# A change to a kernel

A Trainium2 kernel in raw Bass. Each change is traced through the code before it is run; then its result is given, and at the end why.

## The inputs

From the reference program:

~~~python
kernel_name = 'mk_seq_postln_d2_jaxref_r8_462d90'
~~~

The reference program's inputs, by name, type and shape:

~~~text
L0_attn_x: float32 [4, 1024, 128]
L0_attn_gamma: float32 [128]
L0_attn_w_q: float32 [128, 1024]
L0_attn_w_kv: float32 [128, 2048]
L0_attn_null_kv: float32 [16, 4, 64]
L0_attn_q_scale: float32 [64]
L0_attn_k_scale: float32 [64]
L0_attn_w_out: float32 [1024, 128]
L0_ffn_router_w: float32 [8, 128]
L0_ffn_gate_w: float32 [8, 352, 128]
L0_ffn_up_w: float32 [8, 352, 128]
L0_ffn_down_w: float32 [8, 128, 352]
L1_attn_q_weight: float32 [128, 16, 8]
L1_attn_v_weight: float32 [128, 16, 8]
L1_attn_out_w: float32 [128, 128]
L1_attn_out_b: float32 [128]
L1_ffn_gate_w: float32 [128, 16]
L1_ffn_gate_b: float32 [16]
L1_ffn_shared_wg: float32 [128, 64]
L1_ffn_shared_wu: float32 [128, 64]
L1_ffn_shared_wd: float32 [64, 128]
L1_ffn_experts_wg: float32 [16, 128, 64]
L1_ffn_experts_wu: float32 [16, 128, 64]
L1_ffn_experts_wd: float32 [16, 64, 128]
~~~

## The kernel

This version passes the check below. Parts that the changes do not touch are left out, as marked.

~~~python
from contextlib import ExitStack
import numpy as np
import concourse.bass as bass
from concourse import mybir
F32 = mybir.dt.float32
BF16 = mybir.dt.bfloat16
I32 = mybir.dt.int32
U32 = mybir.dt.uint32
ALU = mybir.AluOpType
ACT = mybir.ActivationFunctionType
AX = mybir.AxisListType
P = 128
# ... lines 13 to 16 left out
HG = 4
NG = H // HG
TURNS = NB * NG
KW = HG * DH
NKEY = SEQ + NNULL
NKT = (NKEY + P - 1) // P
# ... lines 23 to 42 left out
TAB = HG * NKT + TT * HG
# ... lines 44 to 46 left out
def constants():
# ... lines 48 to 54 left out
    for g in range(NG):
        h = slice(g * HG, g * HG + HG)
# ... lines 57 to 78 left out
    return {
# ... lines 80 to 83 left out
        "c_gk": bits(gk.reshape(P, NKEY)), "c_edge": bits(edge), "c_selr": bits(selr.reshape(6 * HG, 4, P)),
# ... lines 85 to 87 left out
def build(nc, a, out):
    ctx = ExitStack()
    with ctx:
        def sb(name, shape, dt=F32, scope=ctx):
            return scope.enter_context(nc.sbuf_tensor(name, shape, dt))
# ... lines 93 to 98 left out
        half = sb("half", [P, 2, 64])
# ... lines 100 to 108 left out
        class Norm:
# ... lines 110 to 120 left out
            def vector_stats(self, dve, src, n):
# ... lines 122 to 125 left out
                hold(dve)
# ... lines 127 to 130 left out
                nc.vector.tensor_scalar(self.vareps[:, self.slot(n)], self.mv[:, self.slot(n), :, 1], EPS, None, ALU.add).then_inc(self.var, 1)
            def vector_shift(self, n):
                nc.vector.tensor_scalar(self.minus[:], self.mv[:, 0, :, 0], -1.0, None, ALU.mult).then_inc(self.neg, 1)
            def pool_shift(self, pool, n):
                pool.wait_ge(self.var, n + 1)
                nc.gpsimd.tensor_tensor(self.rstd[:, 0], self.vareps[:, 0], half[:, 0, 0:NB], ALU.pow).then_inc(self.root, 1)
                pool.wait_ge(self.root, n + 1)
                hold(pool)
                pool.wait_ge(self.neg, n - self.since + 1)
                hold(pool)
                nc.gpsimd.tensor_tensor(self.shift[:], self.minus[:], self.rstd[:, 0], ALU.mult).then_inc(self.moved, 1)
# ... lines 142 to 147 left out
            def vector_apply(self, dve, src, dst, n):
                dve.wait_ge(self.root, n + 1)
                for b in range(NB):
                    last = nc.vector.tensor_scalar(dst[:, b, :], src[:, b, :], self.mv[:, self.slot(n), b, 0:1],
                                                   self.rstd[:, self.slot(n), b:b + 1], ALU.subtract, ALU.mult)
# ... lines 153 to 156 left out
            def pool(self, pool, n):
                pool.wait_ge(self.var, n + 1)
                nc.gpsimd.tensor_tensor(self.rstd[:, self.slot(n)], self.vareps[:, self.slot(n)], half[:, 0, 0:NB], ALU.pow).then_inc(self.root, 1)
# ... lines 160 to 168 left out
        with ExitStack() as sc:
            def s1(name):
                spent.append(nc.alloc_semaphore(name))
                return spent[-1]
            wt = sb("wts", [P, 2, 3 * KW], F32, sc)
            wo = sb("wo", [P, 2, 2, D], F32, sc)
            tabs = sb("tabs", [P, NG, TAB], F32, sc)
            GK = sb("GK", [P, NKEY], BF16, sc)
            E = sb("E", [P, TT, 2, 2, DH], BF16, sc)
            selr = sb("selr", [6 * HG, 4, P], BF16, sc)
            nvt = sb("nvt", [NNULL, NG, KW], F32, sc)
            nkT = sb("nkT", [P, 2 * NG, NNULL], F32, sc)
            scl = sb("scl", [P, 3], F32, sc)
            sums = sb("sums", [P, 2, 32], F32, sc)
            ones = sb("ones", [P, 32], F32, sc)
            rows_n = sb("rows_n", [P, 512], F32, sc)
            rows_d = sb("rows_d", [P, 512], F32, sc)
            w1qt = sb("w1qt", [P, D], F32, sc)
            w1v = sb("w1v", [P, D], F32, sc)
            w1m = sb("w1m", [P, D], F32, sc)
            blk = sb("blk", [P, D], F32, sc)
            nks = sb("nks", [H * NNULL, 2, DH], F32, sc)
            nk2 = sb("nk2", [H * NNULL, 2, DH], F32, sc)
            nkss = sb("nkss", [H * NNULL, 2], F32, sc)
            gam = sb("gam", [P, 1], F32, sc)
            xnt = nc.dram_tensor("xnt", (P, NB, TT, P), F32).ap()
            xnst = sb("xnst", [P, 2, NB, P], F32, sc)
            xT = sb("xT", [P, 2, NKEY], F32, sc)
            keyb = sb("keyb", [P, 2, HG * NKT], F32, sc)
            raw = sb("qkraw", [P, 2, 4, 512], F32, sc)
            sq = sb("sq", [P, 4, 512], F32, sc)
# ... lines 200 to 205 stand in the diff
            RT = sb("RT", [6 * HG, SEQ], BF16, sc)
            GQ = sb("GQ", [P, 2, 2, SEQ], BF16, sc)
            QT = sb("QT", [P, 2, 2, SEQ], F32, sc)
            KT = sb("KT", [P, 2, 2, NKEY], F32, sc)
            V = sb("V", [P, 2, NKT, KW], F32, sc)
            Psum = sb("Psum", [P, 2, 2, SEQ], F32, sc)
            Pr = [sb(f"P{i}", [P, 2, NQ[i + 1]], F32, sc) for i in range(4)]
            OT = sb("OT", [P, 2, SEQ], F32, sc)
            rden = sb("rden", [P, 2, 4, 4], F32, sc)
            part = sb("part", [P, 2, 2, 4, D], F32, sc)
            S = [ps(f"S{i}", [P, SEQ], F32, sc) for i in range(2)]
            O = ps("O", [P, SEQ], F32, sc)
            W = [ps(f"W{i}", [P, 512], F32, sc) for i in range(2)]
            ld_x, ld_w, ld_c, ld_f = [s1(f"ld_x{b}") for b in range(NB)], s1("ld_w"), s1("ld_c"), s1("ld_f")
            ld_xw, ld_wo = [s1(f"ld_xw{i}") for i in range(2)], [s1(f"ld_wo{i}") for i in range(2)]
            consts = s1("consts")
            scale_ok, null_ss, null_rn, null_k, null_t, null_te = (
                s1("scale_ok"), s1("null_ss"), s1("null_rn"), s1("null_k"), s1("null_t"), s1("null_te"))
            st_xn, xnt_mm, xnt_ok, ld_rows = [s1(f"st_xn{i}") for i in range(2)], s1("xnt_mm"), s1("xnt_ok"), s1("ld_rows")
            g_mm, g_ok, m_mm, m_ok = s1("g_mm"), s1("g_ok"), s1("m_mm"), s1("m_ok")
            prep_mm, prep_ev = s1("prep_mm"), [s1(f"prep_ev{i}") for i in range(2)]
# ... lines 227 to 232 stand in the diff
            PAST_OUT, PAST_ADD, PAST_SUM = 12, 16, 2
            def probs(p, jt):
                return Psum[:, p] if jt == 0 else Pr[(jt - 1) % 4][:]
            AT = {"P00": "0b", "P01": "0b", "P02": "1b", "P03": "2a", "N0": "3b", "T0": "4b", "V3": "4b", "P10": "5a", "P11": "5b",
                  "P12": "6a", "P13": "6b", "V0": "7a", "V1": "8a", "N1": "8b", "T1": "9b", "V2": "9b", "E0": "10b",
                  "R0": "11a", "S00": "12b", "S01": "12b", "S02": "13b", "S03": "13b", "E1": "14b",
                  "R1": "15a", "S10": "16a", "S11": "16b", "S12": "18a", "S13": "18a"}
            BANK = dict(zip(AT, (0, 1, 1, 0, 0, 0, 1, 1, 0, 1, 0, 1, 0, 1, 0, 1, 1, 0, 0, 1, 0, 1, 1, 0, 1, 0, 0, 1)))
            PREP = tuple(AT)
            PROJ = (("P00", "P01", "P02", "P03"), ("P10", "P11", "P12", "P13"))
            NORMS, TURNED, EDGE, ROOTS = ("N0", "N1"), ("T0", "T1"), ("E0", "E1"), ("R0", "R1")
            VALS = ("V0", "V1", "V2", "V3")
            SPREAD = (("S00", "S01", "S02", "S03"), ("S10", "S11", "S12", "S13"))
            PAIR_BEFORE = {"P03": (1, 1), "N0": (1, 2), "T0": (1, 3), "V3": (1, 3), "R0": (0, 1), "S00": (0, 2), "S01": (0, 2),
                           "S02": (0, 3), "S03": (0, 3)}
            PREP_BEFORE = (("T1", "E0", ("R0", None), ("S00", "S01")), ("P00", "P02", ("P03", None), ("N0", None)))
            def prepared(n, k):
                return len(PREP) * n + PREP.index(k) + 1
            def emptied(n, k):
                same = [j for j in PREP if BANK[j] == BANK[k]]
                return len(same) * n + same.index(k) + 1
            def formed(t, p, j):
                return PAST_OUT + 12 * t + 6 * p + j + 1
# ... lines 256 to 264 stand in the diff
            def bcast(ap, shape):
                return ap.broadcast_to(shape)
            block = sc.enter_context(nc.Block())
            @block.sync
            def _(sp):
                def load_batch(b):
                    sp.dma_start(X[:, :, b, :], a["x"][:, :, b, :]).then_inc(ld_x[b], 16)
                def load_rows(b):
                    sp.dma_start(xT[:, b % 2, NNULL:NKEY].rearrange("p (c n) -> p c n", n=P), xnt[:, b]).then_inc(ld_rows, 16)
                def load_weights(n, r):
                    sp.dma_start(wt[:, r, :], a["w_qkv"][:, bass.ds(n % NG, 1), :].rearrange("p a n -> p (a n)")).then_inc(ld_xw[r], 16)
                def load_out(n, r):
                    sp.dma_start(wo[:, r], a["w_out"][:, bass.ds((n % NG) * 2, 2), :]).then_inc(ld_wo[r], 16)
                def clear(t):
                    sp.dma_start(xg.rearrange("(t p r) d -> p t r d", t=TURNS, p=P)[:, bass.ds(t, 1)].rearrange("p t r d -> p (t r) d"),
                                 zero[:].unsqueeze(1).broadcast_to([P, ZR, D])).then_inc(st_z, 16)
                    sp.dma_start(yg.rearrange("(t p r) d -> p t r d", t=TURNS, p=P)[:, bass.ds(t, 1)].rearrange("p t r d -> p (t r) d"),
                                 zero[:].unsqueeze(1).broadcast_to([P, ZR, D])).then_inc(st_zy, 16)
                load_batch(0)
                sp.dma_start(idf[:], a["c_idf"]).then_inc(ld_f, 16)
                sp.dma_start(gam[:], a["gamma"]).then_inc(ld_f, 16)
                load_weights(0, 0)
                sp.dma_start(scl[:, 0:1], a["q_scale"]).then_inc(ld_c, 16)
                sp.dma_start(scl[:, 1:2], a["k_scale"]).then_inc(ld_c, 16)
                sp.dma_start(sums[:], a["c_pair"]).then_inc(ld_c, 16)
                sp.dma_start(nks[:, 0, :], a["null_k"]).then_inc(ld_c, 16)
                sp.dma_start(nvt[:], a["null_v"]).then_inc(ld_c, 16)
                load_batch(1)
                for dst, src in ((idb, "c_idb"), (tabs, "c_tab"), (selr, "c_selr"), (rank, "c_rank"), (GK, "c_gk"), (E, "c_edge")):
# ... lines 294 to 321 left out
            def _(pe):
                pe.sem_inc(pv, STEPS)
                pe.sem_inc(out_mm, PAST_OUT)
                def free_for_prep(n, k, alone):
                    bank = BANK[k]
# ... lines 327 to 332 left out
                    before = [j for j in PREP[:PREP.index(k)] if BANK[j] == bank]
                    if before:
                        pe.wait_ge(prep_ev[bank], emptied(n, before[-1]))
                    elif not isinstance(n, int) or n:
                        pe.wait_ge(prep_ev[bank], emptied(n - 1, SPREAD[1][2 + bank]))
                def project(n, r, lap, c, j, alone):
# ... lines 339 to 347 left out
                    nc.tensor.matmul(W[BANK[k]][:], wt[:, r, at:at + P], xT[:, n // NG % 2, NNULL + 512 * c:NNULL + 512 * c + 512],
                                     start=True, stop=True).then_inc(prep_mm, 1)
                def norms(n, c, alone):
# ... lines 351 to 353 left out
                    for j in range(4):
                        last = nc.tensor.matmul(W[BANK[k]][32 * j:32 * j + 32, :], sums[:, j % 2, :], sq[:, j, :], start=True, stop=True)
                    last.then_inc(prep_mm, 1)
                def norms_turned(n, c, alone):
                    k = TURNED[c]
                    free_for_prep(n, k, alone)
                    pe.wait_ge(prep_ev[BANK[NORMS[c]]], emptied(n, NORMS[c]))
                    for u in range(4):
                        last = nc.tensor.transpose(W[BANK[k]][:, u * P:(u + 1) * P], rows_n[:, u * P:(u + 1) * P], idf[:])
                    last.then_inc(prep_mm, 1)
                def vals(n, r, j, alone):
                    k = VALS[j]
                    free_for_prep(n, k, alone)
                    for i in range(2):
                        o = W[BANK[k]][:, i * KW:(i + 1) * KW]
# ... lines 369 to 371 left out
                def edges(n, c, alone):
# ... lines 373 to 375 left out
                    w = W[BANK[k]][:].bitcast(BF16).rearrange("p (a n) -> p a n", a=2)
# ... lines 377 to 380 left out
                def roots(n, r, c, alone):
# ... lines 382 to 384 left out
                    w = W[BANK[k]][:].bitcast(BF16)
                    for u in range(4):
                        last = nc.tensor.transpose(w[0:6 * HG, u * P:(u + 1) * P], R[:, 4 * c + u].rearrange("p a b -> p (a b)"), idb[:])
                    if c == 0:
                        last = nc.tensor.matmul(W[BANK[k]][0:NNULL, KW:2 * KW], xT[:, n // NG % 2, SEQ:NKEY], wt[:, r, 2 * KW:], start=True, stop=True)
                    last.then_inc(prep_mm, 1)
                def spread(n, c, j, alone):
                    k = SPREAD[c][j]
                    free_for_prep(n, k, alone)
                    if j == 0:
                        pe.wait_ge(prep_ev[BANK[ROOTS[c]]], emptied(n, ROOTS[c]))
                    nc.tensor.matmul(W[BANK[k]][:], selr[:, j, :], RT[:, 512 * c:512 * c + 512], start=True, stop=True).then_inc(prep_mm, 1)
                def prepare(n, r, lap, at, alone=False):
                    for c in range(2):
                        for j in range(4):
                            if AT[PROJ[c][j]] == at:
                                project(n, r, lap, c, j, alone)
                        if AT[NORMS[c]] == at:
                            norms(n, c, alone)
                        if AT[TURNED[c]] == at:
                            norms_turned(n, c, alone)
                    for j in range(4):
                        if AT[VALS[j]] == at:
                            vals(n, r, j, alone)
                    for c in range(2):
                        if AT[EDGE[c]] == at:
                            edges(n, c, alone)
                        if AT[ROOTS[c]] == at:
                            roots(n, r, c, alone)
                        for j in range(4):
                            if AT[SPREAD[c][j]] == at:
                                spread(n, c, j, alone)
                def scores(t, r, p, jt):
# ... lines 418 to 422 left out
                    if jt == 0:
                        for k in SPREAD[1][2 * p:2 * p + 2]:
                            pe.wait_ge(prep_ev[BANK[k]], emptied(t, k))
                    lag = 2 if jt >= 6 else 1
                    for c in range(0, n, 512):
                        w = min(512, n - c)
                        for hh in range(2):
                            d = slice(hh * DH, (hh + 1) * DH)
                            if c == 0:
                                pe.wait_ge(exp_ok, 2 * STEPS * t + 2 * (STEPS + s - lag) + hh + 1)
                                hold(pe)
# ... lines 434 to 441 left out
                def values(t, r, p, jt):
                    s = p * NKT + jt
                    m = min(P, NKEY - jt * P)
                    if s == 0:
                        pe.wait_ge(prep_ev[BANK["R0"]], emptied(t, "R0"))
                        pe.wait_ge(prep_ev[BANK["V2"]], emptied(t, "V2"))
# ... lines 448 to 451 left out
                    hold(pe)
# ... lines 453 to 460 left out
                def masses(t, p, ahead):
                    pe.wait_ge(add_ok, PAST_ADD + 16 * t + 8 * p + 8)
                    if ahead:
                        pe.wait_ge(prep_ev[0], emptied(t + 1 + p, PREP_BEFORE[p][0]))
# ... lines 465 to 472 left out
                def masses_turned(t, p, ahead):
                    pe.wait_ge(out_ev[0], stored(t, p, 0, 1))
                    if ahead:
                        pe.wait_ge(prep_ev[1], emptied(t + 1 + p, PREP_BEFORE[p][1]))
# ... lines 477 to 483 left out
                def outputs(t, r, lap, p, half_, ahead):
                    if half_ == 0 and p == 0:
                        pe.wait_ge(ld_wo[r], 16 * (lap + 1))
                    for bank in range(2):
                        k = PREP_BEFORE[p][2 + half_][bank]
                        if ahead and k:
                            pe.wait_ge(prep_ev[bank], emptied(t + 1 + p, k))
# ... lines 491 to 493 left out
                    hold(pe)
# ... lines 495 to 543 left out
                for s in range(STEPS + 1):
                    prepare(0, 0, 0, f"{s}a", True)
                    prepare(0, 0, 0, f"{s}b", True)
                    if s == 2:
# ... lines 548 to 556 left out
                        pe.wait_ge(consts, 3)
                    for h in AT_LAPS.get(s, ()):
# ... lines 559 to 567 left out
            def _(act):
                credit(act, ot_ok)
                act.sem_inc(exp_ok, 2 * STEPS)
                def evict(n, c, j):
                    k = PROJ[c][j]
                    act.wait_ge(prep_mm, prepared(n, k))
                    if not isinstance(n, int) or n:
                        act.wait_ge(prep_ev[BANK[SPREAD[c][j]]], emptied(n - 1, SPREAD[c][j]))
                    hold(act)
                    nc.scalar.copy(raw[:, c, j, :], W[BANK[k]][:]).then_inc(prep_ev[BANK[k]], 1)
                def square(n, c, j):
                    k = PROJ[c][j]
                    act.wait_ge(prep_ev[BANK[k]], emptied(n, k))
# ... lines 581 to 584 left out
                    hold(act)
                    nc.scalar.activation(sq[:, j, :], raw[:, c, j, :], ACT.Square).then_inc(sq_ok, 1)
                def edges_out(n, r, c):
                    k = EDGE[c]
                    act.wait_ge(prep_mm, prepared(n, k))
                    nc.scalar.copy(GQ[:, r, :, 512 * c:512 * c + 512],
                                   W[BANK[k]][:].bitcast(BF16).rearrange("p (a n) -> p a n", a=2)).then_inc(prep_ev[BANK[k]], 1)
                def prepare(n, r, s):
                    for c in range(2):
                        for j in range(4):
                            if AT[PROJ[c][j]][:-1] == str(s):
                                evict(n, c, j)
                                square(n, c, j)
                        if AT[EDGE[c]][:-1] == str(s):
                            edges_out(n, r, c)
                def weights(t, r, p, jt):
                    s = p * NKT + jt
                    n, at = NQ[jt], SHALF(jt)
                    m = min(P, NKEY - jt * P)
                    if s == 0:
                        act.wait_ge(tab_ok, t + 1)
                    if jt == 0:
                        act.wait_ge(out_mm, formed(t - 1, p, 0))
                    elif jt <= 4:
                        act.wait_ge(pv, STEPS * t + STEPS + s - 4)
                        act.wait_ge(add_ok, PAST_ADD + 16 * t + 8 * p + jt - 4)
                    else:
                        act.wait_ge(pv, STEPS * t + STEPS + s - 3)
                        act.wait_ge(add_ok, PAST_ADD + 16 * t + 8 * p + jt - 4)
                    for hh in range(2):
                        act.wait_ge(qk, 2 * STEPS * t + 2 * s + hh + 1)
                        hold(act)
                        nc.scalar.activation(probs(p, jt)[0:m, hh, 0:n], S[hh][0:m, at:at + n], ACT.Exp,
                                             bias=keyb[0:m, r, (2 * p + hh) * NKT + jt:(2 * p + hh) * NKT + jt + 1]).then_inc(exp_ok, 1)
                def pair_out(t, p):
                    act.wait_ge(pv, STEPS * t + STEPS + (p + 1) * NKT)
                    act.wait_ge(out_mm, formed(t - 1, p, 5))
                    for k in range(2):
                        hold(act)
                        nc.scalar.copy(OT[:, p, k * 512:(k + 1) * 512], O[:, k * 512:(k + 1) * 512]).then_inc(ot_ok, 1)
                def turn(t, r, ahead):
                    for s in range(STEPS):
                        weights(t, r, s // NKT, s % NKT)
                        if s == 0 and (not isinstance(t, int) or t):
                            pair_out(t - 1, 1)
                        if ahead:
# ... lines 631 to 636 stand in the diff
                        at = NNULL + 512 * (h % 2)
                        to = xT[:, h // 2, at:at + 512].rearrange("p (b n) -> p b n", b=NB)
                    else:
                        to = xnst[:, h % 2]
                        if h >= AHEAD + 2:
# ... lines 642 to 647 stand in the diff
                for s in range(STEPS):
                    prepare(0, 0, s)
                    if s == 2:
                        act.wait_ge(null_t, 1)
# ... lines 652 to 659 stand in the diff
                    turn(2 * i + 2, 0, True)
                turn(TURNS - 1, 1, False)
                pair_out(TURNS - 1, 1)
            @block.vector
            def _(dve):
                credit(dve, *out_ev)
                dve.sem_inc(add_ok, PAST_ADD)
                dve.sem_inc(x_sum, PAST_SUM)
                def rows_out(n, c):
                    k = NORMS[c]
                    dve.wait_ge(prep_mm, prepared(n, k))
                    nc.vector.tensor_copy(rows_n[:], W[BANK[k]][:]).then_inc(prep_ev[BANK[k]], 1)
                def norms_out(n, c):
                    k = TURNED[c]
                    dve.wait_ge(prep_mm, prepared(n, k))
                    if not isinstance(n, int) or n:
                        dve.wait_ge(rn_ok, 8 * n + 4 * c - 4)
                    hold(dve)
                    w = W[BANK[k]][:].rearrange("p (u j x) -> p u j x", u=4, j=4)
# ... lines 679 to 684 stand in the diff
                    nc.vector.tensor_copy(V[:, r, 2 * j:2 * j + 2, :].rearrange("p a n -> p (a n)"), W[BANK[k]][:]).then_inc(prep_ev[BANK[k]], 1)
                def parts(n, c):
                    dve.wait_ge(rn_ok, 8 * n + 4 * c + 4)
                    if not isinstance(n, int) or n:
                        dve.wait_ge(prep_mm, prepared(n - 1, ROOTS[c]))
                    hold(dve)
                    at = 4 * c
                    ga = HG * NKT + at * HG
                    rk, ek = 10 * n + 5 * c, 14 * n + 7 * c
                    heads = lambda x: x.rearrange("p u (a b) -> p u a b", a=2)
                    nc.vector.tensor_tensor(heads(ee[:, 0]), rn[:, c, :, 0:2 * HG].rearrange("p u (j h) -> p u j h", j=4)[:, :, 0:4:2],
                                            heads(rn[:, c, :, 2 * HG:]), ALU.mult).then_inc(e_ok, 1)
                    own = rn[:, c, :, 0:2 * HG]
                    nc.vector.tensor_copy(R[:, at:at + 4, :, 0], own).then_inc(r_ok, 1)
                    dve.wait_ge(e_ok, ek + 1)
                    nc.vector.tensor_tensor(ee[:, 1].rearrange("p u h -> p (u h)"),
                                            tabs[:, bass.ds(n % NG, 1), ga:ga + 4 * HG].rearrange("p a n -> p (a n)"),
                                            ee[:, 0].rearrange("p u h -> p (u h)"), ALU.subtract).then_inc(e_ok, 1)
                    for k in range(2):
                        dve.wait_ge(r_ok, rk + 2 * k + 1)
                        hold(dve)
                        nc.vector.tensor_tensor(rres[:, k], own if k == 0 else rres[:, 0], R[:, at:at + 4, :, k], ALU.subtract).then_inc(r_ok, 1)
                        dve.wait_ge(e_ok, ek + 2 * k + 2)
                        hold(dve)
                        nc.vector.tensor_copy(E[:, at:at + 4, :, :, k], heads(ee[:, k + 1])).then_inc(e_ok, 1)
                        dve.wait_ge(r_ok, rk + 2 * k + 2)
                        hold(dve)
                        nc.vector.tensor_copy(R[:, at:at + 4, :, k + 1], rres[:, k]).then_inc(r_ok, 1)
                        dve.wait_ge(e_ok, ek + 2 * k + 3)
                        hold(dve)
                        nc.vector.tensor_tensor(heads(ee[:, k + 2]), heads(ee[:, k + 1]), E[:, at:at + 4, :, :, k], ALU.subtract).then_inc(e_ok, 1)
                    dve.wait_ge(e_ok, ek + 6)
                    hold(dve)
                    nc.vector.tensor_copy(E[:, at:at + 4, :, :, 2], heads(ee[:, 3])).then_inc(e_ok, 1)
                def roots_out(n, r, c):
                    k = ROOTS[c]
                    dve.wait_ge(prep_mm, prepared(n, k))
                    if c == 0:
                        nc.vector.tensor_copy(V[0:NNULL, r, NKT - 1, :], W[BANK[k]][0:NNULL, KW:2 * KW])
                    nc.vector.tensor_copy(RT[:, 512 * c:512 * c + 512], W[BANK[k]][0:6 * HG, 0:256].bitcast(BF16)).then_inc(prep_ev[BANK[k]], 1)
                def scale(n, r, c, j):
                    k = SPREAD[c][j]
                    dve.wait_ge(prep_mm, prepared(n, k))
                    dve.wait_ge(prep_ev[BANK[PROJ[c][j]]], emptied(n, PROJ[c][j]))
                    hold(dve)
                    if j % 2 == 0:
                        nc.vector.scalar_tensor_tensor(QT[:, r, j // 2, 512 * c:512 * c + 512], raw[:, c, j, :], scl[:, 2:3], W[BANK[k]][:],
                                                       ALU.mult, ALU.mult).then_inc(prep_ev[BANK[k]], 1)
                    else:
                        at = NNULL + 512 * c
                        nc.vector.tensor_tensor(KT[:, r, j // 2, at:at + 512], raw[:, c, j, :], W[BANK[k]][:],
                                                ALU.mult).then_inc(prep_ev[BANK[k]], 1)
                def prepare(n, r, at):
                    for c in range(2):
                        if AT[NORMS[c]] == at:
# ... lines 740 to 746 stand in the diff
                            vals_out(n, r, j)
                    for c in range(2):
                        if AT[ROOTS[c]] == at:
                            roots_out(n, r, c)
# ... lines 751 to 757 stand in the diff
                    s = p * NKT + jt
                    dve.wait_ge(cut, STEPS * t + s + 1)
                    if jt == 1:
                        dve.wait_ge(pv, STEPS * t + STEPS + s)
                    else:
                        dve.wait_ge(add_ok, PAST_ADD + 16 * t + 8 * p + jt - 1)
                    hold(dve)
                    x = Psum[0:m, p, :, Q0[jt]:SEQ]
                    nc.vector.tensor_tensor(x, x, probs(p, jt)[0:m, :, 0:NQ[jt]], ALU.add).then_inc(add_ok, 1)
                def masses_out(t, p):
                    dve.wait_ge(out_mm, formed(t, p, 0))
                    hold(dve)
                    nc.vector.tensor_copy(rows_d[:], W[0][:]).then_inc(out_ev[0], 1)
                def shares_out(t, p):
                    dve.wait_ge(out_mm, formed(t, p, 1))
                    hold(dve)
                    nc.vector.reciprocal(rden[:, p], W[1][:].rearrange("p (u j x) -> p u j x", u=4, j=4)[:, :, :, 0]).then_inc(out_ev[1], 1)
                def outputs_out(t, p, half_):
                    for hh in range(2):
                        dve.wait_ge(out_mm, formed(t, p, 2 + 2 * half_ + hh))
                        if hh == 0:
                            dve.wait_ge(out_ev[1], stored(t, p, 1, 1))
                            dve.wait_ge(x_sum, PAST_SUM + 4 * t + 2 * p + half_ - 1)
                        hold(dve)
                        nc.vector.tensor_tensor(part[:, half_, hh], W[hh][:].rearrange("p (u d) -> p u d", u=4),
                                                rden[:, p, :, 2 * half_ + hh].unsqueeze(2).broadcast_to([P, 4, D]),
                                                ALU.mult).then_inc(out_ev[hh], 1)
                def gather(t, p, half_):
# ... lines 786 to 788 left out
                    hold(dve)
                    nc.vector.tensor_tensor(part[:, half_, 0], part[:, half_, 0], part[:, half_, 1], ALU.add).then_inc(summed, 1)
                    dve.wait_ge(summed, 4 * t + 2 * p + half_ + 1)
                    hold(dve)
                    x = X[:, 4 * half_:4 * half_ + 4, bass.ds(b, 1), :].rearrange("p u a d -> p (u a) d")
                    nc.vector.tensor_tensor(x, x, part[:, half_, 0], ALU.add).then_inc(x_sum, 1)
                def turn(t, r, ahead):
                    past = not isinstance(t, int) or t
                    for s in range(STEPS):
                        if s == 0 and past:
                            prepare(t, r, "18a")
                            add(t - 1, 1, NKT - 1)
# ... lines 801 to 815 left out
                        if s and (s - 1) % NKT and s not in late:
                            add(t, (s - 1) // NKT, (s - 1) % NKT)
# ... lines 818 to 823 left out
                        for k in late.get(s, ()):
                            add(t, k // NKT, k % NKT)
                def finish(t):
                    add(t, 1, NKT - 1)
# ... lines 828 to 835 left out
                nc.vector.memset(half[:, 0, :], -0.5)
                nc.vector.memset(half[:, 1, :], 0.5).then_inc(consts, 1)
                nc.vector.memset(ones[:], 1.0)
                nc.vector.memset(xT[:, :, 0:NNULL], 0.0).then_inc(consts, 1)
# ... lines 840 to 846 left out
                nc.vector.scalar_tensor_tensor(scl[:, 2:3], scl[:, 0:1], ATT_SCALE, scl[:, 1:2], ALU.mult, ALU.mult).then_inc(scale_ok, 1)
                dve.wait_ge(scale_ok, 1)
                nc.vector.tensor_scalar(sums[:, 0, 2:4], sums[:, 0, 0:2], scl[:, 2:3], scl[:, 2:3], ALU.mult, ALU.mult).then_inc(consts, 1)
                nc.vector.tensor_tensor(nks[:, 1, :], nks[:, 0, :], nks[:, 0, :], ALU.mult).then_inc(null_ss, 1)
                dve.wait_ge(null_ss, 1)
                nc.vector.tensor_reduce(nkss[:, 0:1], nks[:, 1, :], AX.X, ALU.add).then_inc(null_ss, 1)
# ... lines 853 to 855 left out
                nc.vector.tensor_scalar(nk2[:], nks[:, 0, :].unsqueeze(1).broadcast_to([H * NNULL, 2, DH]), nkss[:, 1:2], None,
                                        ALU.mult).then_inc(null_k, 1)
# ... lines 858 to 862 left out
                nc.vector.tensor_tensor(w1m[:], S[0][:, 0:D], blk[:], ALU.mult).then_inc(g_ok, 1)
                dve.wait_ge(m_mm, 1)
                nc.vector.tensor_copy(w1q[:, 1, :], S[1][:, 0:D]).then_inc(m_ok, 1)
                for s in range(STEPS + 1):
                    prepare(0, 0, f"{s}a")
                    prepare(0, 0, f"{s}b")
                    for h in DVE_LAPS.get(s, ()):
                        dve.wait_ge(xnt_mm, h - 1)
                        hold(dve)
                        first.vector_apply(dve, half_of(h), xns0[h % 2], h)
                turn(0, 0, True)
                for i in range(TURNS // 2 - 1):
                    turn(2 * i + 1, 1, True)
                    turn(2 * i + 2, 0, True)
                turn(TURNS - 1, 1, False)
                finish(TURNS - 1)
            @block.gpsimd
            def _(pool):
                def tables(n, r):
                    pool.wait_ge(exp_ok, 2 * STEPS * n)
                    hold(pool)
                    nc.gpsimd.tensor_copy(keyb[:, r], tabs[:, bass.ds(n % NG, 1), 0:HG * NKT].rearrange("p a n -> p (a n)")).then_inc(tab_ok, 1)
                    nc.gpsimd.tensor_copy(KT[:, r, :, 0:NNULL], nkT[:, bass.ds((n % NG) * 2, 2), :]).then_inc(nk_ok, 1)
                def root(n, c, u):
                    if u == 0:
                        pool.wait_ge(prep_ev[BANK[TURNED[c]]], emptied(n, TURNED[c]))
                        if not isinstance(n, int) or n:
                            pool.wait_ge(r_ok, 10 * n + 5 * c - 5)
                            pool.wait_ge(e_ok, 14 * n + 7 * c - 7)
                        hold(pool)
# ... lines 893 to 899 stand in the diff
                def null_values(n):
                    pool.wait_ge(prep_ev[BANK["V0"]], emptied(n, "V0"))
                    nc.gpsimd.tensor_copy(V[0:NNULL, n % 2, 0, :], nvt[:, n % NG, :]).then_inc(nv_ok, 1)
                def cut_future(t, p, jt):
                    s = p * NKT + jt
                    m = min(P, NKEY - jt * P)
                    w = min(P - (NNULL if jt == 0 else 0), NQ[jt])
                    pool.wait_ge(exp_ok, 2 * STEPS * t + 2 * STEPS + 2 * s + 2)
                    hold(pool)
                    own = probs(p, jt)[0:m, :, 0:w]
                    nc.gpsimd.affine_select(own, own, [[0, 2], [1, w]], ALU.is_ge, 0.0, base=NNULL if jt == 0 else 0,
                                            channel_multiplier=-1).then_inc(cut, 1)
                def turn(t, r, ahead):
                    past = not isinstance(t, int) or t
                    if ahead:
                        tables(t + 1, 1 - r)
                    for s in range(STEPS):
                        cut_future(t, s // NKT, s % NKT)
                        if ahead:
                            prepare(t + 1, s)
                pool.wait_ge(consts, 1)
                for h in range(2):
                    first.pool(pool, h)
                pool.wait_ge(null_ss, 3)
                nc.gpsimd.tensor_tensor(nkss[:, 1:2], nkss[:, 0:1], half[0:H * NNULL, 0, 0:1], ALU.pow).then_inc(null_rn, 1)
                for h in range(2, TT):
                    first.pool(pool, h)
                pool.wait_ge(ld_c, LDC)
                pool.wait_ge(null_te, 2)
                nc.gpsimd.tensor_copy(keyb[:, 0], tabs[:, 0, 0:HG * NKT]).then_inc(tab_ok, 1)
# ... lines 930 to 953 left out
        def first_of(dve, vals, top, eq, key, mkey, hot, s, n, rk, w):
# ... lines 955 to 959 left out
            nc.vector.tensor_tensor(key, eq, rk, ALU.mult).then_inc(s, 1)
# ... lines 961 to 964 left out
        with ExitStack() as sc:
# ... lines 966 to 988 left out
            which = sb("which", [P, 3, NBLK], F32, sc)
# ... lines 990 to 1160 left out
            def _(dve):
# ... lines 1162 to 1167 left out
                def place_of(c):
                    dve.wait_ge(rk_mm, c + 1)
                    dve.wait_ge(hold_ok, c + 1)
                    nc.vector.tensor_tensor(spot[:, 0], RK[c % 2][:, 0:NB * E0].rearrange("p (b e) -> p b e", b=NB),
                                            held[:].unsqueeze(1).broadcast_to([P, NB, E0]), ALU.add).then_inc(rk_ok, 1)
                    dve.wait_ge(rk_ok, c + 1)
                    nc.vector.tensor_tensor(spot[:, 1], spot[:, 0], hot0[:, c % 2], ALU.mult).then_inc(spot_ok, 1)
                    nc.vector.tensor_tensor(held[:], held[:], TOT[c % 2][:, 0:E0], ALU.add).then_inc(hold_ok, 1)
                    dve.wait_ge(spot_ok, c + 1)
                    with nc.allow_low_precision("row numbers"):
                        nc.vector.tensor_reduce(place[:, c, :], spot[:, 1], AX.X, ALU.add).then_inc(dst_ok, 1)
# ... lines 1179 to 1197 left out
                nc.vector.tensor_reduce(blocks_of[:], over[:], AX.X, ALU.add).then_inc(cnt, 1)
                dve.wait_ge(cnt, 3)
                nc.vector.tensor_tensor(cums[:], blocks_of[:].unsqueeze(1).broadcast_to([P, E0, E0]), below, ALU.mult).then_inc(cnt, 1)
                dve.wait_ge(cnt, 4)
                nc.vector.tensor_reduce(cum[:], cums[:], AX.X, ALU.add).then_inc(cnt, 1)
# ... lines 1203 to 1206 left out
                nc.vector.tensor_tensor(past[:, 1], past[:, 0], blocks_of[:].unsqueeze(1).broadcast_to([P, NBLK, E0]), ALU.mult)
                nc.vector.tensor_reduce(which[:, 0, :], past[:, 0], AX.X, ALU.add).then_inc(cnt, 1)
                dve.wait_ge(cnt, 7)
                nc.vector.tensor_reduce(which[:, 1, :], past[:, 1], AX.X, ALU.add)
                nc.vector.scalar_tensor_tensor(which[:, 2, :], which[:, 0, :], float(FULL // P), jays, ALU.mult, ALU.add).then_inc(cnt, 1)
# ... lines 1212 to 1216 left out
                def step(s, ph, lap):
                    if real(s + 1):
# ... lines 1219 to 1222 left out
                        nc.vector.tensor_tensor(hid[:, k, :], sg[:, k, :], U[k][:, 0:I0], ALU.mult).then_inc(hid_ok, 1)
# ... lines 1224 to 1242 left out
        with ExitStack() as sc:
# ... lines 1244 to 1434 left out
            def _(act):
# ... lines 1436 to 1453 left out
                def exponentials(c):
# ... lines 1455 to 1458 left out
                    for t in range(NB - 1):
                        n = NB - 1 - t
                        w = dist[:, at:at + n, :]
                        nc.scalar.activation(wf[:, t, t + 1:NB, :], w, ACT.Exp, scale=-(DH1 ** -0.5))
                        last = nc.scalar.activation(wf[:, t + 1:NB, t, :], w, ACT.Exp, scale=-(DH1 ** -0.5))
# ... lines 1464 to 1475 left out
                def sigmoids(c):
                    act.wait_ge(lg_ok, c + 1)
                    wait_some(act, ex1_ok, c)
                    nc.scalar.activation(sc1[:, 1], sc1[:, 0], ACT.Exp, scale=-1.0).then_inc(ex_ok, 1)
# ... lines 1480 to 1522 left out
            def _(dve):
                def arrive(c):
                    dve.wait_ge(ld_y[c % 2], 64 * (c // 2 + 1))
                    nc.vector.tensor_tensor(X[:, c], X[:, c], yin[:, c % 2], ALU.add).then_inc(x_ok, 1)
# ... lines 1527 to 1531 left out
                def own_rows(c):
                    dve.wait_ge(norm.done, n2(c) + 1)
                    wait_some(dve, yb_ok, c)
                    nc.vector.tensor_tensor(y1[:], x2[:], ob1[:].unsqueeze(1).broadcast_to([P, NB, D]),
                                            ALU.add).then_inc(yb_pre, 1)
# ... lines 1537 to 1546 left out
                def distances(c):
                    dve.wait_ge(sqd_ok, c + 1)
                    wait_some(dve, wf_ok, c)
                    nc.vector.tensor_reduce(dist[:], sqd[:].rearrange("p a (h d) -> p (a h) d", d=DH1), AX.X,
                                            ALU.add).then_inc(dist_ok, 1)
                def shares(c):
                    dve.wait_ge(wf_ok, c + 1)
                    nc.vector.tensor_reduce(den[:, 0, :], wf[:].rearrange("p t s h -> p t h s"), AX.X,
                                            ALU.add).then_inc(den_ok, 1)
                    dve.wait_ge(den_ok, c + 1)
                    nc.vector.reciprocal(den[:, 1, :], den[:, 0, :]).then_inc(rden_ok, 1)
                    dve.wait_ge(rden_ok, c + 1)
                    nc.vector.tensor_tensor(wn[:], wf[:], den[:, 1, :].rearrange("p (t h) -> p t h", t=NB).unsqueeze(2)
                                            .broadcast_to([P, NB, NB, H1]), ALU.mult).then_inc(wn_ok, 1)
                def weigh(c, g):
# ... lines 1562 to 1565 left out
                    nc.vector.tensor_tensor(prod[:].rearrange("p t s (h d) -> p t (s h) d", d=DH1),
                                            qv[:, 1].rearrange("p s (h d) -> p (s h) d", d=DH1).unsqueeze(1).broadcast_to(shape),
                                            wn[:, 2 * g:2 * g + 2].rearrange("p t s h -> p t (s h)").unsqueeze(3).broadcast_to(shape),
                                            ALU.mult).then_inc(pr_ok, 1)
                    dve.wait_ge(pr_ok, n + 1)
                    nc.vector.tensor_tensor(prod[:, :, 0:2], prod[:, :, 0:2], prod[:, :, 2:4], ALU.add).then_inc(half_ok, 1)
                    dve.wait_ge(half_ok, n + 1)
                    wait_some(dve, o_mm, c)
                    nc.vector.tensor_tensor(o1[:, 2 * g:2 * g + 2], prod[:, :, 0], prod[:, :, 1], ALU.add).then_inc(o1_ok, 1)
                def joined(c):
# ... lines 1576 to 1578 left out
                    nc.vector.tensor_tensor(y2[:], Y1, y1[:], ALU.add).then_inc(yb_ok, 1)
# ... lines 1580 to 1582 left out
                def logits(c):
                    dve.wait_ge(r_mm, c + 1)
                    wait_some(dve, ex_ok, c)
                    nc.vector.tensor_tensor(sc1[:, 0], R, gb1[:].unsqueeze(1).broadcast_to([P, NB, E1]),
                                            ALU.add).then_inc(lg_ok, 1)
                def pick_one(c):
                    dve.wait_ge(ex_ok, c + 1)
                    nc.vector.tensor_scalar(sc1[:, 2], sc1[:, 1], 1.0, None, ALU.add).then_inc(ex1_ok, 1)
                    dve.wait_ge(ex1_ok, c + 1)
                    nc.vector.reciprocal(sc1[:, 3], sc1[:, 2]).then_inc(sig_ok, 1)
                    dve.wait_ge(sig_ok, c + 1)
                    first_of(dve, sc1[:, 3], top[:, 0, :], eq[:], key[:], top[:, 1, :], hot[:, 0], pick1, c, rk, E1)
                def pick_other(c):
                    dve.wait_ge(pick1, 5 * c + 5)
                    nc.vector.scalar_tensor_tensor(rest[:], hot[:, 0], -4.0, sc1[:, 3], ALU.mult, ALU.add).then_inc(rest_ok, 1)
                    dve.wait_ge(rest_ok, c + 1)
                    first_of(dve, rest[:], top[:, 2, :], eq[:], key[:], top[:, 3, :], hot[:, 1], pick2, c, rk, E1)
                def weights(c):
                    dve.wait_ge(pick2, 5 * c + 5)
                    nc.vector.tensor_tensor(top[:, 4, :], top[:, 0, :], top[:, 2, :], ALU.add)
                    nc.vector.tensor_tensor(hot[:, 0], hot[:, 0], hot[:, 1], ALU.add).then_inc(num_ok, 1)
                    dve.wait_ge(num_ok, c + 1)
                    nc.vector.reciprocal(top[:, 5, :], top[:, 4, :])
                    nc.vector.tensor_tensor(rest[:], hot[:, 0], sc1[:, 3], ALU.mult).then_inc(rd_ok, 1)
                    dve.wait_ge(rd_ok, c + 1)
                    nc.vector.tensor_tensor(wt[:, 0, :, 0:E1], rest[:],
                                            top[:, 5, :].unsqueeze(2).broadcast_to([P, NB, E1]), ALU.mult).then_inc(w_ok, 1)
# ... lines 1610 to 1617 left out
                def gated(c, j):
                    n, k = ROWS[j], NJ1 * c + j
                    dve.wait_ge(silu5, k + 1)
                    nc.vector.tensor_tensor(raw[0:n, k % 2, :], sg[0:n, k % 2, :], U[k % 2][0:n, :],
                                            ALU.mult).then_inc(prod_ok, 1)
                def shared(c, j):
# ... lines 1624 to 1627 left out
                    nc.vector.tensor_tensor(hid[0:n, k % 3, :], raw[0:n, k % 2, :], M[0:n, :],
                                            ALU.mult).then_inc(hid5_ok, 1)
                def ended(c):
# ... lines 1631 to 1634 left out
                    nc.vector.scalar_tensor_tensor(xs[:], X[:, c], 2.0, T5, ALU.mult, ALU.add).then_inc(x5_ok, 1)
# ... lines 1636 to 1698 left out
def credit(engine, *signals):
    for signal in signals:
        engine.sem_inc(signal, CREDIT)
def hold(engine):
    engine.nop(nofuse=True)
def layout(x):
# ... lines 1705 to 1711 left out
        for k, (at, rows) in enumerate(KB0):
# ... lines 1713 to 1722 left out
    return {
# ... lines 1724 to 1727 left out
        "null_v": f(nkv[:, :, 1].reshape(NG, HG, NNULL, DH).transpose(2, 0, 1, 3).reshape(NNULL, NG, KW)),
# ... lines 1729 to 1753 left out
~~~

## The check

Each version is built for the chip and then run in the instruction-level simulator with its race detector on. The run must end, and the outputs must be finite and agree with the reference within bounds. A version can fail by a data race, a semaphore race, a deadlock, NaN or inf, wrong values, a read of memory that it has not written, or a refusal by the build. The simulator fills memory that was never written with NaN and refuses most reads of bytes that still belong to an earlier tile.

## Change 1, to the kernel above

~~~diff
--- before.py
+++ after.py
@@ -200,6 +200,7 @@
             nm = sb("nm", [P, 2, 4, 3 * HG], F32, sc)
             rn = sb("rn", [P, 2, 4, 3 * HG], F32, sc)
             powers = half[:].rearrange("p a n -> p (a n)")[:, 64 - 2 * HG:64 + HG]
+            flat, warmed = sb("flat", [P, 4, 4 * 3 * HG], F32, sc), sb("warmed", [P, 1], F32, sc)
             rres = sb("rres", [P, 2, 4, 2 * HG], F32, sc)
             ee = sb("ee", [P, 4, 4, HG], F32, sc)
             R = sb("R", [P, TT, 2 * HG, 3], BF16, sc)
@@ -227,6 +228,7 @@
             out_mm, out_ev = s1("out_mm"), [s1(f"out_ev{i}") for i in range(2)]
             sq_ok, bd_ok, rn_ok, r_ok, e_ok = s1("sq_ok"), s1("bd_ok"), s1("rn_ok"), s1("r_ok"), s1("e_ok")
             tab_ok, nk_ok, nv_ok = s1("tab_ok"), s1("nk_ok"), s1("nv_ok")
+            flat_ok, step_ok, warm = s1("flat_ok"), s1("step_ok"), s1("warm")
             qk, exp_ok, cut, pv, add_ok, ot_ok = s1("qk"), s1("exp_ok"), s1("cut"), s1("pv"), s1("add_ok"), s1("ot_ok")
             summed, x_sum = s1("summed"), s1("x_sum")
             STEPS = 2 * NKT
@@ -256,9 +258,9 @@
             def stored(t, p, bank, j):
                 return CREDIT + 6 * t + 3 * p + j
             AHEAD = 4
-            AT_LAPS = {6: (2, 3), 9: (4, 5), 13: (6, 7)}
-            DVE_LAPS = {4: (2, 3), 9: (4, 5), 13: (6, 7)}
-            ACT_LAPS = {7: (2, 3), 10: (4, 5), 14: (6, 7)}
+            AT_LAPS = {6: (2, 3), 8: (4, 5), 9: (6, 7)}
+            DVE_LAPS = {4: (2, 3), 6: (4, 5), 8: (6, 7)}
+            ACT_LAPS = {7: (2, 3), 8: (4, 5), 10: (6, 7)}
             def half_of(h):
                 return X[:, 4 * (h % 2):4 * (h % 2) + 4, h // 2, :]
             xns0 = [xn[:], Psum[:, 1, 0, 0:CH].rearrange("p (b d) -> p b d", b=NB)]
@@ -631,6 +633,12 @@
                             prepare(t + 1, 1 - r, s)
                         if s == NKT:
                             pair_out(t, 0)
+                def first_roots(c):
+                    act.wait_ge(prep_ev[BANK[TURNED[c]]], emptied(0, TURNED[c]))
+                    if c:
+                        act.wait_ge(step_ok, 7)
+                    hold(act)
+                    nc.scalar.activation(flat[:, 0], nm[:, c].rearrange("p u n -> p (u n)"), ACT.Sqrt).then_inc(flat_ok, 1)
                 def settled(h):
                     act.wait_ge(xnt_mm, h + 1)
                     if h < AHEAD:
@@ -642,6 +650,8 @@
                             act.wait_ge(st_xn[h % 2], 16 * ((h - AHEAD) // 2))
                     nc.scalar.activation(to, S[h % 2][:, 0:CH].rearrange("p (b n) -> p b n", b=NB), ACT.Copy,
                                          scale=gam[:, 0:1]).then_inc(xnt_ok, 1)
+                act.wait_ge(consts, 1)
+                nc.scalar.activation(warmed[:], half[:, 1, 0:1], ACT.Sqrt).then_inc(warm, 1)
                 act.wait_ge(ld_f, 32)
                 settled(0)
                 settled(1)
@@ -652,8 +662,13 @@
                         src = O[:, 0:H * NNULL].rearrange("p (g h k) -> p g h k", g=2 * NG, h=2)
                         for hh in range(2):
                             nc.scalar.copy(nkT[hh * DH:(hh + 1) * DH], src[hh * DH:(hh + 1) * DH, :, hh, :]).then_inc(null_te, 1)
+                    for c in range(2):
+                        if AT[TURNED[c]][:-1] == str(s):
+                            first_roots(c)
                     for h in ACT_LAPS.get(s, ()):
                         settled(h)
+                act.wait_ge(warm, 1)
+                nc.scalar.activation(warmed[:], half[:, 1, 0:1], ACT.Exp).then_inc(warm, 1)
                 turn(0, 0, True)
                 for i in range(TURNS // 2 - 1):
                     turn(2 * i + 1, 1, True)
@@ -679,6 +694,28 @@
                     nc.vector.tensor_copy(nm[:, c, :, 2 * HG:].rearrange("p u (a b) -> p u a b", a=2), w[:, :, 0:4:2, 2:4])
                     nc.vector.tensor_scalar(nm[:, c, :, 0:2 * HG].rearrange("p u (j h) -> p u j h", j=4), w[:, :, :, 0:2], 1e-24, None,
                                             ALU.max).then_inc(prep_ev[BANK[k]], 1)
+                def first_roots(c):
+                    y, a_, b_ = flat[:, 1], flat[:, 2], flat[:, 3]
+                    v, out = nm[:, c].rearrange("p u n -> p (u n)"), rn[:, c].rearrange("p u n -> p (u n)")
+                    k = 7 * c
+                    dve.wait_ge(flat_ok, c + 1)
+                    nc.vector.tensor_scalar(b_, flat[:, 0], 1e-15, None, ALU.max).then_inc(step_ok, 1)
+                    dve.wait_ge(step_ok, k + 1)
+                    nc.vector.reciprocal(y, b_).then_inc(step_ok, 1)
+                    dve.wait_ge(step_ok, k + 2)
+                    hold(dve)
+                    nc.vector.tensor_tensor(a_, y, v, ALU.mult).then_inc(step_ok, 1)
+                    dve.wait_ge(step_ok, k + 3)
+                    nc.vector.tensor_tensor(b_, a_, y, ALU.mult).then_inc(step_ok, 1)
+                    dve.wait_ge(step_ok, k + 4)
+                    nc.vector.tensor_scalar(a_, b_, -0.5, 1.5, ALU.mult, ALU.add).then_inc(step_ok, 1)
+                    dve.wait_ge(step_ok, k + 5)
+                    nc.vector.tensor_tensor(out, y, a_, ALU.mult).then_inc(step_ok, 1)
+                    dve.wait_ge(step_ok, k + 6)
+                    nc.vector.tensor_tensor(rn[:, c, :, 2 * HG:], rn[:, c, :, 2 * HG:], nm[:, c, :, 2 * HG:],
+                                            ALU.mult).then_inc(step_ok, 1)
+                    dve.wait_ge(step_ok, k + 7)
+                    dve.sem_inc(rn_ok, 4)
                 def vals_out(n, r, j):
                     k = VALS[j]
                     dve.wait_ge(prep_mm, prepared(n, k))
@@ -740,7 +777,9 @@
                             rows_out(n, c)
                         if AT[TURNED[c]] == at:
                             norms_out(n, c)
-                    if at == "9b":
+                            if n == 0:
+                                first_roots(c)
+                    if at == ("9b" if n else "5b"):
                         parts(n, 0)
                     for j in range(4):
                         if AT[VALS[j]] == at:
@@ -751,7 +790,7 @@
                         for j in range(4):
                             if AT[SPREAD[c][j]] == at:
                                 scale(n, r, c, j)
-                    if at == "12b":
+                    if at == ("12b" if n else "10a"):
                         parts(n, 1)
                 def add(t, p, jt):
                     m = min(P, NKEY - jt * P)
@@ -893,7 +932,7 @@
                     nc.gpsimd.tensor_tensor(rn[:, c, u], nm[:, c, u], powers, ALU.pow).then_inc(rn_ok, 1)
                 def prepare(n, s):
                     for c, u, at in ((0, 0, 4), (0, 1, 5), (0, 2, 6), (0, 3, 7), (1, 0, 8), (1, 1, 9), (1, 2, 9), (1, 3, 10)):
-                        if s == at:
+                        if s == at and n:
                             root(n, c, u)
                     if s == 11:
                         null_values(n)
~~~

### Trace

1. Hunks in order.
- SBUF: adds `flat` [P,4,48] F32 and `warmed` [P,1].
- Semaphores: adds `flat_ok`, `step_ok`, `warm`.
- Laps: PE 6/8/9, DVE 4/6/8, ACT 7/8/10 for halves (2,3), (4,5), (6,7). They touch `S[h % 2]`, `xns0`, `xnst`, `xnt_mm`, `xnt_ok`, `st_xn`.
- ACT `first_roots`: Sqrt from `nm[:, c]` into `flat[:, 0]`.
- ACT warm-up: Sqrt before the prologue and Exp after it, both into `warmed`.
- ACT step loop: calls `first_roots(c)` at steps 4 and 9.
- DVE `first_roots`: seven operations giving `rn[:, c]`, then `sem_inc(rn_ok, 4)`.
- DVE `prepare`: for n = 0 calls `first_roots` after `norms_out` and moves `parts` to "5b" and "10a".
- Pool `prepare`: skips `root` when n is 0.

2. Values. `powers` takes elements 56 to 67 of `half`: eight of -0.5, then four of 0.5. Pool therefore gave v^-0.5 for eight columns and v^0.5 for four. The new chain has s = sqrt(v), b = max(s, 1e-15), y = 1/b, a = y·v, b = a·y, a = 1.5 - 0.5·b, and out = y·a, one Newton step towards v^-0.5. The last four columns are then multiplied by v, giving v^0.5. The Trainium skill's ScalarE page puts measured sqrt error at 58 ULP, and the Newton step squares that relative error. The sign and operand order of `-0.5, 1.5, ALU.mult, ALU.add` are right.

3. Can v = 0 give NaN? The first eight columns are clamped at 1e-24, whose root 1e-12 exceeds 1e-15. The last four are not clamped: v = 0 gives y = 1e15, a = 0, b = 0, factor 1.5, out 1.5e15, then times v = 0. That is finite, and equals sqrt(0). The sums are of squares, scaled by `scl` twice, so they are not negative.

4. Does ACT read `nm[:, c]` too early? It waits for `prep_ev[BANK["T0"]]`. Bank 0 in PREP order is P00, P03, N0, T0, P11, P13, V1, T1, so the waits are 4 and 8. The increments come from both ACT and DVE, but PE's `free_for_prep` waits for the earlier emptying of the same bank before the next product, so value 4 can only be T0's. The uncounted `tensor_copy` into `nm` precedes the counted `tensor_scalar` on the strict FIFO of DVE. The read is ordered.

5. `flat` reuse. For c = 0 `step_ok` goes 1 to 7, for c = 1 8 to 14, with k = 0 and 7. ACT's second write of `flat[:, 0]` waits `step_ok` 7, past its reader at 1. In the chain, `b_` is written at 1, read at 2, rewritten at 4 and read at 5; `a_` is written at 3, read at 4, rewritten at 5 and read at 6. Each operation waits for the previous count, so no same-engine read-after-write is left to the DRAIN. `v` was written by DVE itself, and the wait on `flat_ok` brings back ACT's wait for `prep_ev`. `out` is written at 6 and its tail updated in place at 7, after `wait_ge(step_ok, k + 6)`.

6. `rn_ok` now has two incrementers. DVE raises it to 4 after `step_ok` 7, and to 8 after 14. `parts(0, 0)` waits for 4 and `parts(0, 1)` for 8, both in DVE after the raise. Pool's first increment belongs to root(1, 0, 0), which waits `prep_ev` for emptied(1, "T0"), done by DVE's `norms_out(1, 0)` long after. Total after n = 0 is 8, matching `8 * n + 4 * c + 4` = 12 for n = 1. The two groups cannot mix.

7. Does Pool overwrite `rn` while DVE still reads it? root(1, 0, 0) waits `r_ok` 5 and `e_ok` 7. `parts(0, 0)` makes five `r_ok` and seven `e_ok` increments. For c = 1 the waits are 10 and 14. These cover both DVE readers. `norms_out(1, 0)` rewriting `nm[:, 0]` follows `flat_ok` 1, which covers the ACT reader.

8. Loop through step 4. PE issues T0 at "4b" after rows from DVE "3b". DVE runs `norms_out(0, 0)`, then waits `flat_ok` 1 before its laps. ACT at s = 4 has no PROJ or EDGE item and its laps start at 7, so it reaches Sqrt needing only DVE's finished T0. DVE continues, runs `parts(0, 0)` at "5b", and its laps (2,3) at s = 4 need `xnt_mm` 1 and 2 from the prologue. No cycle.

9. Laps. PE s = 6 transposes 2 and 3, applied by DVE at 4. DVE s = 6 applies 4 and 5, needing `xnt_mm` 3 and 4, which PE s = 6 gives. ACT s = 7 settles 2 and 3. PE s = 8 transposes 4 and 5 with their S banks freed at ACT 7. DVE s = 8 applies 6 and 7 on `xnt_mm` 5 and 6. ACT s = 8 settles 4 and 5; PE s = 9 transposes 6 and 7; ACT s = 10 settles them. Does the N1/T1 pair close a loop? N1 is emptied at DVE "8b", before the step 8 laps; T1 at PE "9b" precedes PE's step 9 laps; ACT's `first_roots(1)` at 9 needs only T1 emptied and ACT 8, which needs PE 8. It closes forwards.

10. `settled(6)` waits `st_xn[0]` ≥ 16, now at ACT step 10 rather than 14. SP must store half 4 by then. SP's order stands in left-out lines, so whether some later wait lies before that store cannot be read.

11. `parts(0, 0)` reads `tabs` and writes `E`, both loaded by DMA in the constants group. Formerly `rn_ok` came through Pool, which waits `ld_c, LDC`. Is that order now gone? DVE itself reads `scl` and `nks`, of the same `ld_c`, before the prologue, so a wait on `ld_c` must lie in the left-out lines 840 to 846. The skill's DMA page says that partial counts of a shared semaphore prove nothing, so a sound wait there is the full one. Its number is not printed.

12. `parts(0, 1)` at "10a" writes `R[:, 4:8]` and `E[:, 4:8]`. PE's E0 and R0 use c = 0. `ee` and `rres` are shared by both calls on one engine, with the first's readers waited by count. E0 at "10b" needs V2 emptied at DVE "9b", before any wait on ACT 10.

13. Warm-up. `half[:, 1, 0:1]` is written by the memset that raises `consts` to 1, the count ACT awaits. The Exp rewrite of `warmed` waits `warm` 1. Both operands are SBUF [P,1]. The final `warm` increment is followed by all of ACT's turns.

14. Python control. The printed turns use plain integers, so `if n`, `n == 0` and `s == at and n` select n = 0 only. The two new tensors hold 772 bytes a partition; the total cannot be formed.

15. Weighing. Nothing printed fails. The riskiest new access is `parts(0, 0)` at "5b" on `E` and `tabs`, whose order against the DMAs rests on a left-out DVE wait; the new `rn` write itself is closed by `dve.wait_ge(step_ok, k + 7)`. Second is SP's order before the store of half 4. The forecast is a pass.

Verdict before the run: it passes the check (chance of passing: 83 in 100).

### Result

The version passed the check. It also gave the right result on a Trainium2 chip.

## Why change 1 passed

A near version failed with a data race:

~~~text
RaceCondition: Single-core race (core 0)
WRITE(keyb) without proper synchronization with prior op WRITE(keyb) which is Pool instruction #18, but this WRITE is only synchronized with Pool instructions through #14.
Prior Instruction I-15705 :  PL TensorCopy out=[dt.float32@keyb_set+36:[[72, 128], [1, 36]]] in=[dt.float32@tabs_set+68:[[272, 128], [1, 36]]]  update:S[tab_ok]++1
Current Instruction I-7758 : ACT Activation wait:S[warm]>=1 out=[dt.float32@keyb_set+36:[[72, 128], [1, 1]]] in=[dt.float32@half_set+64:[[128, 128], [1, 1]], 0, 1, 0] func=ActivationFunctionType.Exp  update:S[warm]++1
~~~

From that version to this one:

~~~diff
--- before.py
+++ after.py
@@ -201,5 +201,5 @@
             rn = sb("rn", [P, 2, 4, 3 * HG], F32, sc)
             powers = half[:].rearrange("p a n -> p (a n)")[:, 64 - 2 * HG:64 + HG]
-            flat = sb("flat", [P, 4, 4 * 3 * HG], F32, sc)
+            flat, warmed = sb("flat", [P, 4, 4 * 3 * HG], F32, sc), sb("warmed", [P, 1], F32, sc)
             rres = sb("rres", [P, 2, 4, 2 * HG], F32, sc)
             ee = sb("ee", [P, 4, 4, HG], F32, sc)
@@ -652,5 +652,5 @@
                                          scale=gam[:, 0:1]).then_inc(xnt_ok, 1)
                 act.wait_ge(consts, 1)
-                nc.scalar.activation(keyb[:, 1, 0:1], half[:, 1, 0:1], ACT.Sqrt).then_inc(warm, 1)
+                nc.scalar.activation(warmed[:], half[:, 1, 0:1], ACT.Sqrt).then_inc(warm, 1)
                 act.wait_ge(ld_f, 32)
                 settled(0)
@@ -669,5 +669,5 @@
                         settled(h)
                 act.wait_ge(warm, 1)
-                nc.scalar.activation(keyb[:, 1, 0:1], half[:, 1, 0:1], ACT.Exp).then_inc(warm, 1)
+                nc.scalar.activation(warmed[:], half[:, 1, 0:1], ACT.Exp).then_inc(warm, 1)
                 turn(0, 0, True)
                 for i in range(TURNS // 2 - 1):
~~~

The easiest place to break is the table warm-up, because its result is discarded but its write still lands somewhere. The last ACT activation before `turn(0, 0, True)` waits only on `warm`, which ACT itself raises, so that wait adds no order with Pool. In the near version, the message says that ACT was ordered with Pool only through instruction #14, while the copy is #18.

In the near version it wrote `keyb[:, 1, 0:1]`. Pool's `tables(1, 1)` copies the key biases into `keyb[:, 1]`, and its `pool.wait_ge(exp_ok, 2 * STEPS * n)` is met at once by `act.sem_inc(exp_ok, 2 * STEPS)`. The message names this pair: I-15705 is Pool's TensorCopy into `keyb_set+36`, and I-7758 is ACT's Exp with `wait:S[warm]>=1` on the same offset. The offset is slot 1 (36 elements per slot). Had ACT landed last, exp(0.5) would have replaced one bias per partition (not run).

The earlier Sqrt write was ordered: Pool waits `null_te` 2, raised by ACT after it, before reaching its turns.

Here `sb("warmed", [P, 1], F32, sc)` gives both activations a private buffer. The rule, from the message, is that two engines' writes to the same bytes need a semaphore path. For the new root chain, `dve.wait_ge(step_ok, k + 7)` before `dve.sem_inc(rn_ok, 4)` keeps the handover sound.

The trace in hindsight. The forecast was right. Steps 4 to 9 decided it: bank order, `step_ok` 7 and 14, `rn_ok` 4 and 8, `r_ok` 5 and 10, and `e_ok` 7 and 14 all recount, as do the 772 bytes of step 14.

Step 9 is false in "needs only T1 emptied and ACT 8": `first_roots(1)` also has `act.wait_ge(step_ok, 7)`, met by DVE's first chain before T1 is emptied.

Step 13 checked the two warm-up activations but never asked whether another engine touches their destination, where the near version failed; step 15 ranked another access riskiest.

Steps 10 and 11 rested on left-out lines, and step 9 on unprinted PE waits. The pass settles them for the checker, and the chip gave the right result.

To carry over. When a throwaway activation is added to load a table early, check that no other engine writes its destination, including a buffer slot that a credited semaphore lets that engine fill ahead of time.
